# A change to a kernel

A Trainium2 kernel in raw Bass. Each change is traced through the code before it is run; then its result is given, and at the end why.

## The inputs

The reference program's inputs, by name, type and shape:

~~~text
x: float32 [16, 128, 128]
ctx_1024: float32 [16, 77, 128]
g_xattn: float32 [1]
g_ffn: float32 [1]
L0_xattn_Wq_c: float32 [128, 128]
L0_xattn_bq_c: float32 [128]
L0_xattn_Wk_s: float32 [128, 128]
L0_xattn_bk_s: float32 [128]
L0_xattn_Wv_s: float32 [128, 128]
L0_xattn_bv_s: float32 [128]
L0_xattn_Wq_s: float32 [128, 128]
L0_xattn_bq_s: float32 [128]
L0_xattn_Wk_c: float32 [128, 128]
L0_xattn_bk_c: float32 [128]
L0_xattn_Wv_c: float32 [128, 128]
L0_xattn_bv_c: float32 [128]
L0_xattn_Wg: float32 [128, 256]
L0_xattn_bg: float32 [128]
L0_ffn_gate_w: float32 [8, 128]
L0_ffn_gate_b: float32 [8]
L0_ffn_w0: float32 [8, 256, 128]
L0_ffn_b0: float32 [8, 256]
L0_ffn_w1: float32 [8, 256, 128]
L0_ffn_b1: float32 [8, 256]
L0_ffn_w2: float32 [8, 128, 256]
L0_ffn_b2: float32 [8, 128]
~~~

## The kernel

This version passes the check below. Parts that the changes do not touch are left out, as marked.

~~~python
from contextlib import ExitStack
import concourse.bass as bass
from concourse import mybir
F32 = mybir.dt.float32
F32R = mybir.dt.float32r
BF16 = mybir.dt.bfloat16
I32 = mybir.dt.int32
ALU = mybir.AluOpType
ACT = mybir.ActivationFunctionType
AX = mybir.AxisListType.X
B = 16
L = 128
D = 128
S = 77
E = 8
H = 256
G = 2
# ... lines 18 to 24 stand in the diff
FAR = 1.0e30
# ... lines 26 to 36 stand in the diff
N_PACK = len(W_NAMES) * D + len(V_NAMES) + 2 * E
FIRST_W = 4
# ... lines 39 to 47 stand in the diff
            return stack.enter_context(nc.sbuf_tensor(name, shape, dt))
        def sem(name):
            return stack.enter_context(nc.semaphore(name))
        x_res = sb("x_res", [128, B, D])
# ... lines 52 to 58 stand in the diff
             [(n, i * D) for i, n in enumerate(W_NAMES[:FIRST_W])]
             + [(n, N_FIRST + i * D) for i, n in enumerate(W_NAMES[FIRST_W:])]}
        V = {n: pack[:, FIRST_W * D + i:FIRST_W * D + i + 1] for i, n in enumerate(V_NAMES)}
        o = FIRST_W * D + len(V_NAMES)
        gate_wT, gate_bB = pack[:, o:o + E], pack[:, o + E:o + 2 * E]
        ident = cst[:, C_ID:C_ID + 128]
        interpT = cst[0:S, C_IT:C_IT + L]
        A1T = sb("A1T", [128, D])
        A2T = sb("A2T", [128, D])
        U1 = sb("U1", [128, D])
# ... lines 69 to 76 stand in the diff
        stat = sb("stat", [128, 2, B, 6])
        mv = sb("mv", [128, 2, B, 2])
        var = sb("var", [128, 2, B])
        rstd = sb("rstd", [128, 2, B])
        halfn = sb("halfn", [128, G])
        xln = sb("xln", [128, B, D])
        tT = sb("tT", [128, 2, G * L + G * S])
        Gs = sb("Gs", [128, 2, 2, G * S])
        sr = sb("sr", [128, NG, 2 * G])
        mx = sb("mx", [128, NG, 2 * G])
        tot = sb("tot", [128, NG, 2 * G])
        nb = sb("nb", [128, NG, 2 * G])
        rs = sb("rs", [128, NG, 2 * G])
        rcp = sb("rcp", [128, NG, 2 * G])
# ... lines 91 to 99 left out
        rows = sb("rows", [128, B, 2, ROW])
        x3T = sb("x3T", [128, 2, G * L])
        Q = 2 * G
        lg = sb("lg", [128, G, E])
        lg2 = sb("lg2", [128, G, E])
        m1 = sb("m1", [128, B])
        m2 = sb("m2", [128, B])
# ... lines 107 to 112 stand in the diff
        pos = sb("pos", [128, NG, 2, G], I32)
        end_i = sb("end_i", [1, E], I32)
        nbk_i = sb("nbk_i", [E, 1], I32)
        nbk = sb("nbk", [E, 1])
        bcum = sb("bcum", [E, 1])
        cmp = sb("cmp", [E, NBLK])
        es = sb("es", [1, 2, NBLK])
# ... lines 120 to 145 stand in the diff
        s_fold = sem("fold_products")
        s_folded = sem("folded_weights")
# ... lines 148 to 151 left out
        s_mixp, s_gate, s_mix, s_mT, s_x2 = sem("mix_products"), sem("gate_tanh"), sem("mix"), sem("mix_T"), sem("x2")
# ... lines 153 to 161 left out
        s_scat = sem("scattered")
        s_cnt, s_end, s_padw = sem("counts"), sem("list_ends"), sem("pads_written")
# ... lines 164 to 186 stand in the diff
            if 0 <= g < NG:
                do(g)
        lg_ps = bank[7][:, 256:256 + G * E].rearrange("p (q e) -> p q e", q=G)
        rk_ps = bank[0][:, 416:416 + G * E]
        def four(table, engine, most):
            return nc.values_load_multi_w_load_instructions(
                table, engines=[engine], min_val=0, max_val=most,
                skip_runtime_bounds_check_because="the table's entries are made within these bounds")[1]
        def write_pads(eng, engine, e0):
            for e, n in enumerate(four(end_i[0:1, e0:e0 + 4], engine, (E - 1) * LIST + T), start=e0):
                eng.dma_start(xs[bass.ds(n, L), :], pad[:, e, :]).then_inc(s_padw, 16)
        def stage(do, j):
            if 0 <= j < NBLK:
                do(j)
        block = stack.enter_context(nc.Block())
# ... lines 202 to 208 stand in the diff
            sp.dma_start(x0[:, 0:G, :], xv[:, 0:G, :]).then_inc(s_x0, 16)
            sp.dma_start(pack[:, 0:N_FIRST], wpack[:, 0:N_FIRST]).then_inc(s_pack, 16)
            sp.dma_start(c_in[:, 0:Q, :], cv[:, 0:Q, :]).then_inc(s_c[0], 16)
            sp.dma_start(x0[:, G:Q, :], xv[:, G:Q, :]).then_inc(s_x[0], 16)
            sp.dma_start(pack[:, N_FIRST:N_PACK], wpack[:, N_FIRST:N_PACK]).then_inc(s_pack2, 16)
            sp.dma_start(x_res[:, Q:2 * Q, :], xv[:, Q:2 * Q, :]).then_inc(s_x[1], 16)
# ... lines 215 to 251 stand in the diff
            pool.memset(one16[:, :], 1.0).then_inc(s_setup, 1)
            pool.memset(ones[:, :], 1.0).then_inc(s_setup, 1)
            pool.memset(P1[:, :, :, S:128], 0.0).then_inc(s_setup, 1)
            pool.memset(sr[:, :, :], 0.0).then_inc(s_setup, 1)
            pool.memset(mx[:, :, :], 0.0).then_inc(s_setup, 1)
# ... lines 257 to 263 stand in the diff
                                   ALU.pow).then_inc(done, 1)
            def Lpw(g):
# ... lines 266 to 268 left out
            def scatter_row(j, k):
                def scatter_batch(g):
                    if (j, k) == (0, 0):
                        if g == 0:
# ... lines 273 to 278 stand in the diff
                return scatter_batch
            pool.memset(pad[:, :, :], 0.0).then_inc(s_padz, 1)
            pool.wait_ge(s_pack, 16)
            for i, n in enumerate(("bq_c", "bq_s")):
                ins = pool.tensor_copy(bq_rep[:, i, :], V[n].to_broadcast([128, D]))
            ins.then_inc(s_bqr, 1)
# ... lines 285 to 290 stand in the diff
                step(Lpw, i)
# ... lines 292 to 315 stand in the diff
            act.wait_ge(s_fold, 2)
# ... lines 317 to 329 stand in the diff
                    act.activation(dst[:, :], bank[5][:, i * D:i * D + D], ACT.Copy).then_inc(s_folded, 1)
                act.activation(bth, bank[6][:, 0:1], ACT.Copy, scale=0.5).then_inc(s_folded, 1)
            def A2(g):
# ... lines 333 to 335 left out
                act.activation(tT[:, g % 2, :], bank[0][:, 0:G * L + G * S], ACT.Copy).then_inc(s_tT, 1)
            def A4(g):
# ... lines 338 to 341 left out
                act.activation(Gs[:, p, 0, :], bank[1][:, 0:G * S], ACT.Identity, bias=g1b).then_inc(s_gs, 1)
                act.activation(Gs[:, p, 1, :], bank[1][:, G * S:2 * G * S], ACT.Identity, bias=g2b).then_inc(s_gs, 1)
                act.activation(sr[0:S, g, G:2 * G], bank[1][0:S, 2 * G * S:2 * G * S + G], ACT.Identity,
                               bias=k2s[0:S, :], scale=SCALE).then_inc(s_gs, 1)
            def B2(g):
# ... lines 347 to 350 left out
                for j in range(G):
                    act.activation(P1[:, p, j, 0:S], bank[2][:, j * S:j * S + S], ACT.Exp, bias=nb[:, g, j:j + 1],
                                   scale=SCALE, accum_out=rs[:, g, j:j + 1])
                for j in range(G):
                    ins = act.activation(P2[:, p, j, :], bank[2][0:S, 256 + j * L:256 + j * L + L], ACT.Exp,
                                         bias=nb[0:S, g, G + j:G + j + 1], scale=SCALE,
                                         accum_out=rs[0:S, g, G + j:G + j + 1])
                ins.then_inc(s_exp, 1)
            def B5(g):
# ... lines 360 to 362 left out
                act.activation(PT[:, g % 2, :, :, :].rearrange("p a b c -> p (a b c)"), bank[3][:, :],
                               ACT.Copy).then_inc(s_ptc, 1)
            def B7(g):
# ... lines 366 to 368 left out
                act.activation(TT[:, g % 2, :, :].rearrange("p a b -> p (a b)"), bank[4][:, :], ACT.Copy).then_inc(s_tt, 1)
            def C2(g):
                p = g % 2
                act.wait_ge(s_mixp, g + 1)
# ... lines 373 to 379 stand in the diff
                act.wait_ge(s_rows, g + 1)
                act.activation(rows[:, G * g:G * g + G, 1, 0:D], rows[:, G * g:G * g + G, 0, 0:D], ACT.Copy).then_inc(s_copy, 1)
            def D5(g):
                act.wait_ge(s_x3p, g + 1)
# ... lines 384 to 389 stand in the diff
                step(A4, i - 1)
                step(A2, i)
                step(C2, i - 4)
                step(B5, i - 3)
# ... lines 394 to 427 stand in the diff
                did("link", ins)
                after("link")
            at = {}
            def did(name, ins, signal=s_v):
                counted[signal] = counted.get(signal, 0) + 1
                ins.then_inc(signal, 1)
                at[name] = (signal, counted[signal])
            counted = {}
            def after(name):
                dve.wait_ge(*at[name])
            def batches(g):
                return range(G * g, G * g + G)
            def stats(n, g):
                for j in batches(g):
                    ins = dve.bn_stats(stat[:, n, j, :], x_res[:, j, :])
                did(("stats", n), ins)
            def aggregate(n, g):
                after(("stats", n))
                for j in batches(g):
                    ins = dve.bn_aggr(mv[:, n, j, :], stat[:, n, j, :])
                did(("mean_var", n, g), ins)
            def variance(n, g, done):
                after(("mean_var", n, g))
                dve.tensor_scalar(var[:, n, G * g:G * g + G], mv[:, n, G * g:G * g + G, 1], EPS, None,
                                  ALU.add).then_inc(done, 1)
# ... lines 453 to 459 left out
            def Lap(g):
                dve.wait_ge(s_rstd1, g + 1)
                for j in batches(g):
                    ins = dve.tensor_scalar(xln[:, j, :], x_res[:, j, :], mv[:, 0, j, 0:1], rstd[:, 0, j:j + 1],
                                            ALU.subtract, ALU.mult)
                ins.then_inc(s_xln, 1)
            def B1a(g):
                dve.wait_ge(s_sc, g + 1)
                dve.tensor_reduce(mx[:, g, 0:G], bank[2][:, 0:G * S].rearrange("p (g s) -> p g s", g=G), AX, ALU.max)
                did("max", dve.tensor_reduce(mx[0:S, g, G:2 * G], bank[2][0:S, 256:512].rearrange("p (g s) -> p g s", g=G),
                                             AX, ALU.max))
# ... lines 471 to 477 stand in the diff
                after("row_max")
                dve.tensor_tensor(nb[:, g, :], sr[:, g, :], tot[:, g, :], ALU.subtract).then_inc(s_nb, 1)
            def B3a(g):
                dve.wait_ge(s_exp, g + 1)
                did("inverse", dve.reciprocal(rcp[:, g, :], rs[:, g, :]))
            def B3b(g):
                p = g % 2
                after("inverse")
                for j in range(G):
                    dve.tensor_scalar(P1[:, p, j, 0:S], P1[:, p, j, 0:S], rcp[:, g, j:j + 1], None, ALU.mult)
                for j in range(G):
                    ins = dve.tensor_scalar(P2[:, p, j, :], P2[:, p, j, :], rcp[0:S, g, G + j:G + j + 1], None, ALU.mult)
                ins.then_inc(s_prob, 1)
            def C3a(g):
                p = g % 2
                dve.wait_ge(s_gate, g + 1)
                did("dif", dve.scalar_tensor_tensor(dif[:, p, :], bank[5][:, 0:256], V["bv_s"], s2c[:, p, :],
                                                    ALU.add, ALU.subtract))
            def C3b(g):
                p = g % 2
                after("dif")
                did("gd", dve.scalar_tensor_tensor(gd[:, p, :], th[:, p, :], 1.0, dif[:, p, :], ALU.add, ALU.mult))
            def C3c(g):
                p = g % 2
                after("gd")
                if g >= 2:
                    dve.wait_ge(s_mT, g - 1)
                dve.scalar_tensor_tensor(mix[:, p, :], gd[:, p, :], 0.5, s2c[:, p, :],
                                         ALU.mult, ALU.add).then_inc(s_mix, 1)
# ... lines 507 to 528 left out
            def largest(k, g):
                return (m1, m2)[k][:, G * g:G * g + G]
# ... lines 531 to 536 left out
                    did("largest", dve.tensor_reduce(largest(k, g), logits[k], AX, ALU.max))
                return largest_logit
            def R_equal(k):
                def which_are_largest(g):
                    after("largest")
                    did("equal", dve.tensor_tensor(eq[:, :, :], logits[k], batch_spread(largest(k, g)), ALU.is_equal))
                return which_are_largest
            def R_key(g):
                after("equal")
                did("key", dve.tensor_tensor(key[:, :, :], eq[:, :, :], expert_row(cst[:, C_REV:C_REV + E]), ALU.mult))
            def R_first(g):
                after("key")
                did("first", dve.tensor_reduce(km[:, :], key[:, :, :], AX, ALU.max))
            def R_onehot(k):
                def first_of_equals(g):
                    after("first")
                    did(("onehot", k), dve.tensor_tensor(oh[:, k, :, :], key[:, :, :], batch_spread(km[:, :]), ALU.is_equal))
                return first_of_equals
            def R_mask(g):
                after(("onehot", 0))
                did("masked", dve.scalar_tensor_tensor(lg2[:, :, :], oh[:, 0, :, :], -FAR, lg[:, :, :], ALU.mult, ALU.add))
            def R_both(g):
                after(("onehot", 1))
                did("both", dve.tensor_tensor(hot[:, g, 0:G, :], oh[:, 0, :, :], oh[:, 1, :, :], ALU.add), s_oh)
            def R_count(g):
                after("both")
                after("counts")
                with nc.allow_low_precision(reason="whole numbers below 256"):
                    did("counts", dve.tensor_reduce(hot[:, g + 1, G, :], hot[:, g, :, :].rearrange("p q e -> p e q"),
                                                    AX, ALU.add), s_cntg)
            def R_place(g):
                dve.wait_ge(s_rank, g + 1)
                ranks = rk_ps.rearrange("p (a x) -> p a x", a=1).to_broadcast([128, 2, G * E])
                did("place", dve.tensor_tensor(prod[:, :, :, :].rearrange("p k q e -> p k (q e)"),
                                               oh[:, :, :, :].rearrange("p k q e -> p k (q e)"), ranks, ALU.mult), s_rkr)
            def R_pos(g):
# ... lines 573 to 590 stand in the diff
                    set_destinations()
                step(Lst, i)
# ... lines 593 to 596 left out
                step(Lap, i - 1)
                step(R_onehot(0), i - 8)
# ... lines 599 to 604 stand in the diff
                step(R_key, i - 8)
                step(Dap, i - 7)
# ... lines 607 to 611 left out
                step(C3c, i - 6)
                step(R_count, i - 8)
# ... lines 614 to 619 stand in the diff
                step(R_logits, i - 7)
                step(B1c, i - 3)
# ... lines 622 to 629 stand in the diff
            dve.tensor_scalar(nbk[:, :], nbk_i[:, :], cst[0:E, C_LIST:C_LIST + 1], None, ALU.subtract).then_inc(s_tabv, 1)
            dve.wait_ge(s_tab, 1)
            link(dve.tensor_copy(bcum[:, :], bank[3][0:E, 1:2]))
            dve.tensor_scalar(cmp[:, :], cst[0:E, C_JS:C_JS + NBLK], bcum[:, 0:1], None, ALU.is_ge).then_inc(s_tabv, 1)
# ... lines 634 to 699 stand in the diff
            bqr_c, bqr_s = bq_rep[:, 0, :], bq_rep[:, 1, :]
            pe.matmul(bank[4][:, 0:D], W["Wk_s"], W["Wq_c"], start=True, stop=True)
# ... lines 702 to 704 left out
            for i, (a, b) in enumerate(((W["Wq_c"], V["bk_s"]), (W["Wk_c"], V["bq_s"]), (W["Wq_s"], V["bk_c"]),
# ... lines 706 to 708 left out
            def fold_gate():
# ... lines 710 to 714 left out
                pe.matmul(bank[6][:, 0:1], ident, V["bg"], start=False, stop=True).then_inc(s_fold, 1)
            issued = {"transposes": 0, "ranks": 0}
            def A1(g):
# ... lines 718 to 720 left out
                if g == 0:
                    pe.wait_ge(s_cst, 16)
# ... lines 723 to 726 left out
                for j in range(G):
                    pe.transpose(bank[0][:, G * L + j * S:G * L + j * S + S], c_in[:, G * g + j, :], cst[0:S, C_ID:C_ID + S])
                for j in range(G):
                    ins = pe.transpose(bank[0][:, j * L:j * L + L], xln[:, G * g + j, :], ident)
                ins.then_inc(s_tp, 1)
# ... lines 732 to 738 stand in the diff
                cT = tT[:, p, G * L:G * L + G * S]
                pe.matmul(bank[1][:, 0:G * S], A1T[:, :], cT, start=True, stop=True)
                pe.matmul(bank[1][:, G * S:2 * G * S], A2T[:, :], cT, start=True, stop=True)
                for j in range(G):
                    ins = pe.matmul(bank[1][0:S, 2 * G * S + j:2 * G * S + j + 1], cT[:, j * S:j * S + S], u2,
                                    start=True, stop=True)
                ins.then_inc(s_g, 1)
            def A5(g):
# ... lines 747 to 751 left out
                pe.matmul(bank[2][:, 0:G * S], U1[:, :], cT, start=True, stop=False, skip_group_check=True)
                for j in range(G):
                    pe.matmul(bank[2][:, j * S:j * S + S], tT[:, p, j * L:j * L + L], Gs[:, p, 0, j * S:j * S + S],
                              start=False, stop=(j == G - 1), skip_group_check=True)
# ... lines 756 to 759 left out
            def B4(g):
# ... lines 761 to 764 left out
                for j in range(G):
                    pe.transpose(bank[3][:, j * L:j * L + L], P1[:, p, j, :], ident)
# ... lines 767 to 779 left out
                ins.then_inc(s_t, 1)
# ... lines 781 to 787 stand in the diff
                    pe.wait_ge(s_x2, g)
# ... lines 789 to 793 left out
            def C4(g):
                p = g % 2
                pe.wait_ge(s_mix, g + 1)
                for j in range(G):
                    ins = pe.transpose(bank[6][:, 256 + j * L:256 + j * L + L], mix[:, p, j * L:j * L + L], ident)
                ins.then_inc(s_mT, 1)
            def D4(g):
# ... lines 801 to 804 left out
                for j in range(G):
                    ins = pe.transpose(bank[7][:, j * L:j * L + L], rows[:, G * g + j, 0, 0:D], ident)
# ... lines 807 to 813 left out
            def R2(g):
# ... lines 815 to 824 left out
                for j in range(G - 1):
                    pe.matmul(R[:, j + 1:G, :], one16[:, :], hot[:, g, j:j + 1, :].to_broadcast([128, G - 1 - j, E]),
                              start=False, stop=False, skip_group_check=True)
                pe.matmul(R, lt16[:, :], hot[:, g, 0:G, :], start=False, stop=True, skip_group_check=True).then_inc(s_rank, 1)
            for i in range(NG + LAG):
# ... lines 830 to 841 left out
            pe.wait_ge(s_cntg, NG)
            pe.matmul(bank[3][0:E, 0:1], hot[:, NG, G, :], one16[:, 0:1], start=True, stop=True)
            pe.matmul(bank[3][0:1, 8:8 + E], one16[:, 0:1], hot[:, NG, G, :], start=True, stop=True).then_inc(s_cnt, 1)
            pe.wait_ge(s_tabv, 1)
            pe.wait_ge(s_end, 1)
            pe.matmul(bank[3][0:E, 1:2], cst[0:E, C_UT:C_UT + E], nbk[:, :], start=True, stop=True).then_inc(s_tab, 1)
            pe.wait_ge(s_tabv, 2)
            pe.matmul(bank[3][0:1, 16:16 + NBLK], ones[0:E, 0:1], cmp[:, :], start=True, stop=True)
            pe.matmul(bank[3][0:1, 16 + NBLK:16 + 2 * NBLK], nbk[:, :], cmp[:, :], start=True, stop=True).then_inc(s_tab, 1)
            for _ in range(OPENERS):
                pe.matmul(bank[0][:, 0:128], one16[:, :], one16[:, :], start=True, stop=True)
            expert = [None] * NTAB
            def load_expert(j):
                if j == 0:
                    pe.wait_ge(s_table, 1)
# ... lines 857 to 895 stand in the diff
    from concourse.bass_utils import run_bass_kernel_spmd
    a = {k: np.asarray(v) for k, v in inputs.items()}
    f = np.float32
    def xa(n):
        return a["L0_xattn_" + n]
    def col(v):
        return np.broadcast_to(v.reshape(-1, 1), (128, 1))
    wgT = xa("Wg").T
    wpack = np.concatenate(
        [xa("Wq_c"), xa("Wk_s"), xa("Wq_s"), xa("Wk_c")]
        + [col(xa(n)) for n in ("bq_c", "bk_s", "bq_s", "bk_c", "bv_s", "bv_c", "bg")]
# ... lines 907 to 915 stand in the diff
    lo = np.floor(at).astype(np.int32)
    w = at - lo.astype(f)
    for i in range(L):
        consts[lo[i], C_IT + i] += f(1) - w[i]
        consts[min(lo[i] + 1, S - 1), C_IT + i] += w[i]
    consts[:, C_LT:C_LT + 128] = np.triu(np.ones((128, 128)), 1)
    consts[0:E, C_UT:C_UT + E] = np.triu(np.ones((E, E)))
    consts[:, C_REV:C_REV + E] = E - np.arange(E)
    consts[:, C_BASE:C_BASE + E] = np.arange(E) * (LIST // L)
# ... lines 925 to 933 stand in the diff
    for name, v in feeds.items():
        v = np.ascontiguousarray(v)
        arrays[f"in_{name}"] = v
        args.append(nc.dram_tensor(f"in_{name}", v.shape, mybir.dt.from_np(v.dtype), kind="ExternalInput").ap())
    out = nc.dram_tensor("out", (B, L, D), F32, kind="ExternalOutput").ap()
    flamingo_kernel(nc, *args, out)
    r = run_bass_kernel_spmd(nc, [arrays], core_ids=[0])
    return r.results[0]["out"]
~~~

## The check

Each version is built for the chip and then run in the instruction-level simulator with its race detector on. The run must end, and the outputs must be finite and agree with the reference within bounds. A version can fail by a data race, a semaphore race, a deadlock, NaN or inf, wrong values, a read of memory that it has not written, or a refusal by the build. The simulator fills memory that was never written with NaN and refuses most reads of bytes that still belong to an earlier tile.

## Change 1, to the kernel above

~~~diff
--- before.py
+++ after.py
@@ -18,7 +18,6 @@
 NG = B // G
 NQ = NG // 2
 T = B * L
-CHUNKS = [(0, 2), (2, 4), (4, 8), (8, 12), (12, 14), (14, 16)]
 SCALE = 1.0 / float(D) ** 0.5
 EPS = 1e-5
 OPENERS = 80
@@ -26,11 +25,12 @@
 LIST = T + L
 NBLK = 2 * T // L + E - 1
 NTAB = (NBLK + 3) // 4 * 4
-NX = 8
+AHEAD = 12
+NW = 6
+WROW = 2 * H + 4
 IDLE = E - 1
 ROW = D + 4
 XS_ROWS = E * LIST + IDLE * L
-Y_ROWS = 2 * T + (E + IDLE) * L
 W_NAMES = ["Wq_c", "Wk_s", "Wq_s", "Wk_c", "Wv_s", "Wv_c", "WvT_s", "WvT_c", "WgT_1", "WgT_2"]
 V_NAMES = ["bq_c", "bk_s", "bq_s", "bk_c", "bv_s", "bv_c", "bg", "g_x", "g_f"]
 LAG = 8
@@ -39,9 +39,8 @@
 N_FIRST = FIRST_W * D + len(V_NAMES) + 2 * E
 C_ID, C_IT, C_LT, C_UT, C_REV, C_BASE, C_JS, C_LIST = 0, 128, 256, 384, 392, 400, 408, 408 + NBLK
 N_CONST = C_LIST + E
-def flamingo_kernel(nc, x, ctx_in, wpack, w01, w2, b01, b2, consts, dests, pads, out):
+def flamingo_kernel(nc, x, ctx_in, wpack, w01, w2, b2, consts, dests, pads, out):
     xs = nc.dram_tensor("xs_lists", (XS_ROWS, ROW), F32).ap()
-    ys = nc.dram_tensor("y_rows", (Y_ROWS, D), F32).ap()
     stack = ExitStack()
     with stack:
         def sb(name, shape, dt=F32):
@@ -52,7 +51,7 @@
         c_in = sb("c_in", [S, B, D])
         pack = sb("pack", [128, N_PACK])
         cst = sb("cst", [128, N_CONST])
-        dest = sb("dest", [128, 2, B], I32)
+        dest = sb("dest", [128, B], I32)
         pad = sb("pad", [128, E + IDLE, ROW])
         pad_i = sb("pad_i", [128, E + IDLE])
         W = {n: pack[:, o:o + D] for n, o in
@@ -69,8 +68,8 @@
         AG1T = sb("AG1T", [128, D])
         AG2T = sb("AG2T", [128, D])
         bq_rep = sb("bq_rep", [128, 2, D])
-        vec = sb("vec", [128, 8])
-        g1b, g2b, u2, k1s, k2s, bth, tgx, tgf = (vec[:, i:i + 1] for i in range(8))
+        vec = sb("vec", [128, 10])
+        g1b, g2b, u2, k1s, k2s, bth, tgx, tgf, half_p, half_m = (vec[:, i:i + 1] for i in range(10))
         lt16 = sb("lt16", [128, 128], BF16)
         one16 = sb("one16", [128, 128], BF16)
         ones = sb("ones", [128, 8])
@@ -107,6 +106,8 @@
         eq = sb("eq", [128, G, E])
         key = sb("key", [128, G, E])
         km = sb("km", [128, G])
+        gap = sb("gap", [128, NG, G])
+        lean = sb("lean", [128, NG, G])
         oh = sb("oh", [128, 2, G, E])
         hot = sb("hot", [128, NG + 1, G + 1, E], BF16)
         prod = sb("prod", [128, 2, G, E])
@@ -120,26 +121,18 @@
         e_i = sb("e_i", [1, NTAB], I32)
         off = sb("off", [1, NBLK])
         r_i = sb("r_i", [1, NTAB], I32)
-        wd = sb("wd", [128, 4, B])
-        w01_f = sb("w01_f", [128, E, 2 * H])
-        w01_h = sb("w01_h", [128, E, 2 * H], F32R)
-        w01_l = sb("w01_l", [128, E, 2 * H], F32R)
+        before_i = sb("before_i", [1, NTAB], I32)
+        wb = sb("wb", [128, NW, WROW])
         w2_f = sb("w2_f", [128, E, 2, D])
-        b01_B = sb("b01_B", [128, E, 2 * H])
         b2_B = sb("b2_B", [128, E, D])
-        xb = sb("xb", [128, NX, ROW])
-        xh = sb("xh", [128, 2, 128], F32R)
-        xl = sb("xl", [128, 2, 128], F32R)
-        sl = sb("sl", [128, 2, H])
-        hb = sb("hb", [128, 2, 2 * H])
-        ab = sb("ab", [128, 2, H])
-        aT = sb("aT", [128, 2, H])
-        yb = sb("yb", [128, NX, D])
-        yin = sb("yin", [128, 2, B, D])
+        xb = sb("xb", [128, NBLK, ROW])
+        xT = sb("xT", [128, 2, 128])
+        sl = sb("sl", [128, 3, H])
+        aT = sb("aT", [128, 3, H])
+        yr = sb("yr", [128, 2, D])
+        yb = sb("yb", [128, NBLK, D])
         bank = [stack.enter_context(nc.psum_tensor(f"bank{i}", [128, 512], F32)) for i in range(8)]
-        s_pack, s_cst, s_dest, s_pad, s_w2, s_b01, s_b2 = (
-            sem("in_" + n) for n in "pack cst dest pad w2 b01 b2".split())
-        s_w01 = [sem(f"in_w01_{h}") for h in range(2)]
+        s_pack, s_cst, s_dest, s_pad, s_w2, s_b2 = (sem("in_" + n) for n in "pack cst dest pad w2 b2".split())
         s_x = [sem(f"in_x{q}") for q in range(NQ)]
         s_c = [sem(f"in_c{h}") for h in range(2)]
         s_setup = sem("setup_memsets")
@@ -164,23 +157,18 @@
         s_tab = sem("table_products")
         s_tabv = sem("table_steps")
         s_table = sem("tables_ready")
-        s_wsp = sem("w01_hi")
-        s_wsl = sem("w01_lo")
         s_x0 = sem("in_x_first_group")
         s_padm = sem("pads_made")
         s_padz = sem("pads_zero")
-        s_xb = [sem(f"block_in{b}") for b in range(NX)]
-        s_sc2 = [sem(f"block_out{b}") for b in range(NX)]
-        s_f1, s_f2, s_f3, s_f4, s_f5, s_f6 = (sem(n) for n in "blk_xT blk_hi blk_lo blk_h blk_silu blk_act".split())
-        s_f6a = sem("blk_h0")
-        s_f7, s_f8, s_f9, s_f10 = (sem(n) for n in "blk_aT blk_aT_in_sbuf blk_y blk_y_in_sbuf".split())
-        s_seen = sem("block_seen")
-        s_yin = [[sem(f"y_in{k}_{c}") for c in range(len(CHUNKS))] for k in range(2)]
-        s_y2 = sem("second_choice_weighted")
-        s_o1 = sem("first_choice_added")
-        s_fin = sem("final_rows")
-        s_out = sem("stored")
-        s_wts = sem("choice_weights")
+        s_xb = [sem(f"block_in{b}") for b in range(NBLK)]
+        s_wb = [sem(f"block_weights{b}") for b in range(NW)]
+        s_f1, s_f2, s_f4, s_f5, s_f6, s_f9, s_f10 = (
+            sem(n) for n in "blk_xT blk_xT_in_sbuf blk_h blk_silu blk_act blk_y blk_y_weighted".split())
+        s_yr = sem("blk_y_biased")
+        s_landed = sem("blocks_landed")
+        s_go = sem("block_may_land")
+        s_gap, s_lean, s_wts = sem("logit_gaps"), sem("gap_tanh"), sem("choice_weights")
+        s_pre = sem("x2_stored")
         s_v = sem("vector_step")
         s_a = sem("scalar_step")
         def step(do, g):
@@ -202,7 +190,9 @@
         xv = x.rearrange("b l d -> l b d")
         cv = ctx_in.rearrange("b l d -> l b d")
         ov = out.rearrange("b l d -> l b d")
-        yv = ys[0:2 * T, :].rearrange("(k b l) d -> l k b d", k=2, b=B)
+        orows = out.rearrange("b l d -> (b l) d")
+        def h_bank(j, h):
+            return bank[2 + 2 * (j % 2) + h]
         @block.sync
         def _(sp):
             x0 = x_res[:, 0:Q, :]
@@ -215,37 +205,45 @@
             sp.dma_start(c_in[:, Q:B, :], cv[:, Q:B, :]).then_inc(s_c[1], 16)
             for q in range(2, NQ):
                 sp.dma_start(x_res[:, q * Q:q * Q + Q, :], xv[:, q * Q:q * Q + Q, :]).then_inc(s_x[q], 16)
-            sp.dma_start(w01_f[:, 0:E // 2, :], w01[:, 0:E // 2, :]).then_inc(s_w01[0], 16)
-            sp.dma_start(w01_f[:, E // 2:E, :], w01[:, E // 2:E, :]).then_inc(s_w01[1], 16)
             sp.dma_start(w2_f[:, :, :, :], w2).then_inc(s_w2, 16)
-            sp.dma_start(b01_B[:, :, :], b01.partition_broadcast(128)).then_inc(s_b01, 16)
             sp.dma_start(b2_B[:, :, :], b2.partition_broadcast(128)).then_inc(s_b2, 16)
-            sp.wait_ge(s_padm, 1)
-            sp.dma_start(xs[E * LIST:XS_ROWS, :].rearrange("(i p) d -> p i d", p=L),
-                         pad[:, E:E + IDLE, :]).then_inc(s_padw, 16)
+            for q in range(NQ):
+                sp.wait_ge(s_x2, 2 * q + 2)
+                sp.dma_start(ov[:, q * Q:q * Q + Q, :], x_res[:, q * Q:q * Q + Q, :]).then_inc(s_pre, 16)
             sp.wait_ge(s_end, 1)
             write_pads(sp, mybir.EngineType.SP, 0)
             sp.wait_ge(s_table, 1)
-            first_row = four(r_i[0:1, 0:4], mybir.EngineType.SP, XS_ROWS - L)
-            sp.wait_ge(s_padw, 16 * (E + 1))
+            expert = [None] * NTAB
+            def load_weights(j):
+                if j % 4 == 0:
+                    expert[j:j + 4] = four(e_i[0:1, j:j + 4], mybir.EngineType.SP, E - 1)
+                if j >= NW:
+                    sp.wait_ge(s_f6, 2 * (j - NW + 1))
+                sp.dma_start(wb[:, j % NW, :], w01[bass.ds(expert[j], 1), :, :].rearrange("a p n -> p (a n)")
+                             ).then_inc(s_wb[j % NW], 16)
+            def load_block(j):
+                if j % 4 == 0:
+                    first_row[j:j + 4] = four(r_i[0:1, j:j + 4], mybir.EngineType.SP, XS_ROWS - L)
+                sp.dma_start(xb[:, j, :], xs[bass.ds(first_row[j], L), :]).then_inc(s_xb[j], 16)
+            def permit(j):
+                before = sp.value_load(before_i[0:1, j:j + 1], min_val=16, max_val=16 * NBLK + 16)
+                sp.wait_ge(s_landed, before)
+                sp.sem_inc(s_go, 1)
+            first_row = [None] * NTAB
+            for j in range(NW):
+                load_weights(j)
+            sp.wait_ge(s_padw, 16 * E)
+            sp.wait_ge(s_landed, 16)
             sp.wait_ge(s_scat, 16 * 2 * B)
-            def load_block(j):
-                sp.dma_start(xb[:, j % NX, :], xs[bass.ds(first_row[j % 4], L), :]).then_inc(s_xb[j % NX], 16)
+            for j in range(AHEAD):
+                load_block(j)
+            sp.wait_ge(s_pre, 16 * NQ)
             for j in range(NBLK):
-                if j % 4 == 0 and j > 0:
-                    first_row = four(r_i[0:1, j:j + 4], mybir.EngineType.SP, XS_ROWS - L)
-                if j >= NX:
-                    sp.wait_ge(s_sc2[j % NX], 16 * (j // NX))
-                load_block(j)
-            for b in range(NX):
-                sp.wait_ge(s_sc2[b], 16 * len(range(b, NBLK, NX)))
-            for c, (first, end) in enumerate(CHUNKS):
-                for k in (1, 0):
-                    sp.dma_start(yin[:, k, first:end, :], yv[:, k, first:end, :]).then_inc(s_yin[k][c], 16)
-            for c, (first, end) in enumerate(CHUNKS):
-                sp.wait_ge(s_fin, c + 1)
-                sp.dma_start(ov[:, first:end, :], x_res[:, first:end, :]).then_inc(s_out, 16)
-            sp.wait_ge(s_out, 16 * len(CHUNKS))
+                stage(load_block, j + AHEAD)
+                stage(load_weights, j + NW)
+                stage(permit, j - 1)
+            permit(NBLK - 1)
+            sp.wait_ge(s_landed, 16 * (NBLK + 1))
         @block.gpsimd
         def _(pool):
             pool.memset(halfn[:, :], -0.5).then_inc(s_setup, 1)
@@ -257,7 +255,8 @@
             pool.memset(rs[:, :, :], 1.0).then_inc(s_setup, 1)
             pool.memset(e_i[:, :], 0).then_inc(s_setup, 1)
             pool.memset(r_i[:, :], 0).then_inc(s_setup, 1)
-            pool.wait_ge(s_setup, 9)
+            pool.memset(before_i[:, :], 16).then_inc(s_setup, 1)
+            pool.wait_ge(s_setup, 10)
             def power(n, g, have, done):
                 pool.wait_ge(have, g + 1)
                 pool.tensor_tensor(rstd[:, n, G * g:G * g + G], var[:, n, G * g:G * g + G], halfn[:, :],
@@ -273,6 +272,7 @@
                             pool.wait_ge(s_dst, 1)
                         pool.wait_ge(s_pos, g + 1)
                         pool.wait_ge(s_copy, g + 1)
+                        pool.wait_ge(s_wts, g + 1)
                     pool.indirect_dma_start(
                         xs, bass.IndirectOffsetOnAxis(ap=pos[:, g, k, j:j + 1], axis=0),
                         rows[:, G * g + j, k, :], None).then_inc(s_scat, 16)
@@ -285,6 +285,9 @@
             pool.wait_ge(s_pad, 16)
             pool.wait_ge(s_padz, 1)
             pool.tensor_copy(pad[:, :, D:D + 1].rearrange("p i a -> p (i a)"), pad_i[:, :]).then_inc(s_padm, 1)
+            pool.wait_ge(s_padm, 1)
+            pool.dma_start(xs[E * LIST:XS_ROWS, :].rearrange("(i p) d -> p i d", p=L),
+                           pad[:, E:E + IDLE, :]).then_inc(s_landed, 16)
             for i in range(NG + LAG):
                 step(scatter_row(0, 0), i - 8)
                 step(scatter_row(0, 1), i - 8)
@@ -292,24 +295,26 @@
                 step(Dpw, i - 6)
                 step(scatter_row(1, 0), i - 8)
                 step(scatter_row(1, 1), i - 8)
-            def scatter(j, b):
+            for j in range(NBLK):
+                pool.wait_ge(s_go, j + 1)
                 pool.wait_ge(s_f10, j + 1)
-                pool.sem_inc(s_seen, 1)
                 pool.indirect_dma_start(
-                    ys, bass.IndirectOffsetOnAxis(ap=xb[:, b, D:D + 1].bitcast(I32), axis=0),
-                    yb[:, b, :], None).then_inc(s_sc2[b], 16)
-            for j in range(NBLK):
-                scatter(j, j % NX)
+                    orows, bass.IndirectOffsetOnAxis(ap=xb[:, j, D:D + 1].bitcast(I32), axis=0),
+                    yb[:, j, :], None, bounds_check=T - 1, oob_is_err=False,
+                    compute_op=ALU.add).then_inc(s_landed, 16)
         @block.scalar
         def _(act):
             act.dma_start(cst[:, :], consts).then_inc(s_cst, 16)
-            act.dma_start(dest[:, :, :], dests).then_inc(s_dest, 16)
+            act.dma_start(dest[:, :], dests).then_inc(s_dest, 16)
             act.dma_start(pad_i[:, :], pads).then_inc(s_pad, 16)
             act.wait_ge(s_cst, 16)
             act.activation(lt16[:, :], cst[:, C_LT:C_LT + 128], ACT.Copy).then_inc(s_folded, 1)
             act.wait_ge(s_pack, 16)
             act.activation(tgx, V["g_x"], ACT.Tanh).then_inc(s_folded, 1)
             act.activation(tgf, V["g_f"], ACT.Tanh).then_inc(s_folded, 1)
+            act.wait_ge(s_folded, 3)
+            act.activation(half_p, tgf, ACT.Copy, scale=0.5)
+            act.activation(half_m, tgf, ACT.Copy, scale=-0.5).then_inc(s_folded, 1)
             act.wait_ge(s_fold, 1)
             for i, dst in enumerate((A1T, A2T, U1)):
                 act.activation(dst[:, :], bank[4][:, i * D:i * D + D], ACT.Copy).then_inc(s_folded, 1)
@@ -317,13 +322,10 @@
             for i, (dst, sc) in enumerate(((g1b, 1.0), (g2b, 1.0), (u2, 1.0), (k1s, SCALE), (k2s, SCALE))):
                 ins = act.activation(dst, bank[2][:, i:i + 1], ACT.Copy, scale=sc)
                 ins.then_inc(s_folded, 1)
-            act.wait_ge(s_folded, 11)
-            act.wait_ge(s_setup, 9)
+            act.wait_ge(s_folded, 12)
+            act.wait_ge(s_setup, 10)
             act.activation(sr[:, :, 0:G], k1s.rearrange("p (a b) -> p a b", a=1).to_broadcast([128, NG, G]),
                            ACT.Copy).then_inc(s_folded, 1)
-            def round_weights(e):
-                act.wait_ge(s_w01[e // (E // 2)], 16)
-                act.activation(w01_h[:, e, :], w01_f[:, e, :], ACT.Copy).then_inc(s_wsp, 1)
             def copy_gate():
                 act.wait_ge(s_fold, 3)
                 for i, dst in enumerate((AG1T, AG2T)):
@@ -373,7 +375,7 @@
                 if g >= 2:
                     act.wait_ge(s_mix, g - 1)
                 if g == 0:
-                    act.wait_ge(s_folded, 15)
+                    act.wait_ge(s_folded, 16)
                 act.activation(s2c[:, p, :], bank[5][:, 256:512], ACT.Identity, bias=V["bv_c"])
                 act.activation(th[:, p, :], bank[6][:, 0:256], ACT.Tanh, bias=bth, scale=0.5).then_inc(s_gate, 1)
             def Dcp(g):
@@ -384,6 +386,9 @@
                 if g >= 2:
                     act.wait_ge(s_lg, g - 1)
                 act.activation(x3T[:, g % 2, :], bank[7][:, 0:256], ACT.Copy).then_inc(s_x3T, 1)
+            def Wth(g):
+                act.wait_ge(s_gap, g + 1)
+                act.activation(lean[:, g, :], gap[:, g, :], ACT.Tanh, scale=0.5).then_inc(s_lean, 1)
             for i in range(NG + LAG):
                 if i == 3:
                     copy_gate()
@@ -394,34 +399,23 @@
                 step(D5, i - 5)
                 step(Dcp, i - 5)
                 step(B7, i - 3)
+                step(Wth, i - 6)
                 step(B2, i - 1)
-            for e in range(E):
-                round_weights(e)
-            act.wait_ge(s_wts, 1)
-            act.activation(wd[:, 1, :], wd[:, 0, :], ACT.Exp).then_inc(s_wts, 1)
             act.wait_ge(s_end, 1)
             act.wait_ge(s_padm, 1)
             write_pads(act, mybir.EngineType.Activation, 4)
             act.preload_act_table(ACT.Silu)
             def F2(j):
                 act.wait_ge(s_f1, j + 1)
-                act.activation(xh[:, j % 2, :], bank[j % 2][:, 0:128], ACT.Copy).then_inc(s_f2, 1)
+                act.activation(xT[:, j % 2, :], bank[j % 2][:, 0:128], ACT.Copy).then_inc(s_f2, 1)
             def F5(j):
-                act.wait_ge(s_f6a, j + 1)
-                act.activation(sl[:, j % 2, :], hb[:, j % 2, H:2 * H], ACT.Silu).then_inc(s_f5, 1)
-            def F8(j):
-                act.wait_ge(s_f7, j + 1)
-                act.activation(aT[:, j % 2, :], bank[4 + j % 2][:, 0:H], ACT.Copy).then_inc(s_f8, 1)
-            for k in range(-3, NBLK + 1):
+                for h in range(2):
+                    act.wait_ge(s_f4, 2 * j + h + 1)
+                    act.activation(sl[:, j % 3, h * 128:h * 128 + 128], h_bank(j, h)[:, 128:256],
+                                   ACT.Silu, bias=wb[:, j % NW, 2 * H + 2 + h:2 * H + 3 + h]).then_inc(s_f5, 1)
+            for k in range(-3, NBLK):
                 stage(F2, k + 3)
                 stage(F5, k + 1)
-                stage(F8, k)
-            act.wait_ge(s_wts, 3)
-            for c, (first, end) in enumerate(CHUNKS):
-                act.wait_ge(s_yin[1][c], 16)
-                for t in range(first, end):
-                    ins = act.activation(yin[:, 1, t, :], yin[:, 1, t, :], ACT.Copy, scale=wd[:, 1, t:t + 1])
-                ins.then_inc(s_y2, 1)
         @block.vector
         def _(dve):
             def link(ins):
@@ -471,7 +465,7 @@
             def B1b(g):
                 after("max")
                 if g == 0:
-                    dve.wait_ge(s_folded, 12)
+                    dve.wait_ge(s_folded, 13)
                 dve.wait_ge(s_gs, 3 * (g + 1))
                 did("row_max", dve.scalar_tensor_tensor(tot[:, g, :], mx[:, g, :], SCALE, sr[:, g, :], ALU.mult, ALU.add))
             def B1c(g):
@@ -573,18 +567,25 @@
                 after("place")
                 with nc.allow_low_precision(reason="whole numbers below 2**24, summed in float32"):
                     dve.tensor_reduce(pos[:, g, :, :], prod[:, :, :, :], AX, ALU.add).then_inc(s_pos, 1)
-            def weight_rest(e):
-                dve.wait_ge(s_wsp, e + 1)
-                dve.tensor_tensor(w01_l[:, e, :], w01_f[:, e, :], w01_h[:, e, :].bitcast(F32),
-                                  ALU.subtract).then_inc(s_wsl, 1)
-            dve.wait_ge(s_setup, 9)
+            def W_gap(g):
+                after("largest")
+                dve.tensor_tensor(gap[:, g, :], largest(0, g), largest(1, g), ALU.subtract).then_inc(s_gap, 1)
+            def W_rows(g):
+                dve.wait_ge(s_lean, g + 1)
+                if g == 0:
+                    dve.wait_ge(s_folded, 4)
+                for k, half in enumerate((half_p, half_m)):
+                    ins = dve.tensor_scalar(rows[:, G * g:G * g + G, k, D + 1:D + 2].rearrange("p b a -> p (b a)"),
+                                            lean[:, g, :], half, half_p, ALU.mult, ALU.add)
+                ins.then_inc(s_wts, 1)
+            dve.wait_ge(s_setup, 10)
             def set_destinations():
                 dve.wait_ge(s_cst, 16)
                 did("counts", dve.tensor_copy(hot[:, 0, G, :], cst[:, C_BASE:C_BASE + E]))
                 dve.wait_ge(s_dest, 16)
                 for k in range(2):
-                    dve.tensor_copy(rows[:, :, k, D:D + 1].bitcast(I32).rearrange("p b a -> p (b a)"), dest[:, k, :])
-                    ins = dve.memset(rows[:, :, k, D + 1:ROW], 0.0)
+                    dve.tensor_copy(rows[:, :, k, D:D + 1].bitcast(I32).rearrange("p b a -> p (b a)"), dest[:, :])
+                    ins = dve.memset(rows[:, :, k, D + 2:ROW], 0.0)
                 ins.then_inc(s_dst, 1)
             for i in range(NG + LAG):
                 if i == 3:
@@ -599,6 +600,7 @@
                 step(Dva, i - 7)
                 step(R_mask, i - 8)
                 step(R_max(1), i - 8)
+                step(W_gap, i - 8)
                 step(B3a, i - 4)
                 step(R_equal(1), i - 8)
                 step(B3b, i - 4)
@@ -614,6 +616,7 @@
                 step(B1a, i - 3)
                 step(Lva, i)
                 step(R_place, i - 8)
+                step(W_rows, i - 8)
                 step(B1b, i - 3)
                 step(R_pos, i - 8)
                 step(C5, i - 6)
@@ -622,8 +625,6 @@
                 step(R_max(0), i - 7)
                 step(Dst, i - 6)
                 step(R_equal(0), i - 7)
-            link(dve.tensor_tensor(wd[:, 0, :], m2[:, :], m1[:, :], ALU.subtract))
-            dve.sem_inc(s_wts, 1)
             dve.wait_ge(s_cnt, 1)
             dve.tensor_copy(end_i[:, :], bank[3][0:1, 8:8 + E]).then_inc(s_end, 1)
             link(dve.tensor_scalar(nbk_i[:, :], bank[3][0:E, 0:1], 1.0 / L, (L - 1.0) / L - 0.498, ALU.mult, ALU.add))
@@ -634,66 +635,37 @@
             dve.wait_ge(s_tab, 2)
             link(dve.tensor_copy(es[:, :, :].rearrange("p a j -> p (a j)"), bank[3][0:1, 16:16 + 2 * NBLK]))
             dve.tensor_scalar(e_i[:, 0:NBLK], es[:, 0, :], E - 1.0, None, ALU.min)
+            dve.tensor_scalar(before_i[:, 0:NBLK], es[:, 1, :], 16.0, 16.0, ALU.mult, ALU.add)
             dve.tensor_scalar(off[:, :], es[:, 0, :], float(LIST), None, ALU.mult).then_inc(s_tabv, 1)
             dve.wait_ge(s_tabv, 3)
             link(dve.scalar_tensor_tensor(off[:, :], es[:, 1, :], -float(L), off[:, :], ALU.mult, ALU.add))
             link(dve.scalar_tensor_tensor(r_i[:, 0:NBLK], cst[0:1, C_JS:C_JS + NBLK], float(L), off[:, :], ALU.mult, ALU.add))
             dve.sem_inc(s_table, 1)
-            for e in range(0, E):
-                weight_rest(e)
-            dve.wait_ge(s_wts, 2)
-            link(dve.tensor_scalar(wd[:, 2, :], wd[:, 1, :], 1.0, None, ALU.add))
-            link(dve.reciprocal(wd[:, 3, :], wd[:, 2, :]))
-            link(dve.tensor_scalar(wd[:, 0, :], wd[:, 3, :], tgf, None, ALU.mult))
-            dve.tensor_tensor(wd[:, 1, :], wd[:, 1, :], wd[:, 0, :], ALU.mult).then_inc(s_wts, 1)
-            dve.wait_ge(s_b01, 16)
             dve.wait_ge(s_b2, 16)
             expert = [None] * NTAB
             def load_expert(j):
                 if j % 4 == 0:
                     expert[j:j + 4] = four(e_i[0:1, j:j + 4], mybir.EngineType.DVE, E - 1)
-            def F3(j):
-                p = j % 2
-                dve.wait_ge(s_f2, j + 1)
-                dve.tensor_tensor(xl[:, p, :], bank[p][:, 0:128], xh[:, p, :].bitcast(F32), ALU.subtract).then_inc(s_f3, 1)
-            def F6a(j):
-                p = j % 2
-                b01e = b01_B[:, bass.ds(expert[j], 1), :].rearrange("p a h -> p (a h)")
-                dve.wait_ge(s_f4, j + 1)
-                dve.tensor_tensor(hb[:, p, :], bank[2 + p][:, :], b01e, ALU.add).then_inc(s_f6a, 1)
-            def F6b(j):
-                p = j % 2
-                dve.wait_ge(s_f5, j + 1)
-                dve.tensor_tensor(ab[:, p, :], hb[:, p, 0:H], sl[:, p, :], ALU.mult).then_inc(s_f6, 1)
-            def F10(j):
+            def F6(j):
+                for h in range(2):
+                    dve.wait_ge(s_f5, 2 * j + h + 1)
+                    dve.scalar_tensor_tensor(aT[:, j % 3, h * 128:h * 128 + 128],
+                                             h_bank(j, h)[:, 0:128],
+                                             wb[:, j % NW, 2 * H + h:2 * H + h + 1],
+                                             sl[:, j % 3, h * 128:h * 128 + 128], ALU.add, ALU.mult).then_inc(s_f6, 1)
+            def F10a(j):
                 b2e = b2_B[:, bass.ds(expert[j], 1), :].rearrange("p a d -> p (a d)")
                 dve.wait_ge(s_f9, j + 1)
-                if j >= NX:
-                    dve.wait_ge(s_sc2[j % NX], 16 * (j // NX))
-                dve.tensor_tensor(yb[:, j % NX, :], bank[6 + j % 2][:, 0:D], b2e, ALU.add).then_inc(s_f10, 1)
-            for k in range(-3, NBLK + 2):
-                stage(F6b, k)
-                stage(load_expert, k + 1)
-                stage(F6a, k + 1)
-                stage(F10, k - 1)
-                stage(F3, k + 3)
-            def first_choice(c):
-                dve.wait_ge(s_yin[0][c], 16)
-                for t in range(*CHUNKS[c]):
-                    ins = dve.scalar_tensor_tensor(x_res[:, t, :], yin[:, 0, t, :], wd[:, 0, t:t + 1], x_res[:, t, :],
-                                                   ALU.mult, ALU.add)
-                did(("first", c), ins)
-            def second_choice(c):
-                first, end = CHUNKS[c]
-                after(("first", c))
-                dve.wait_ge(s_y2, c + 1)
-                dve.tensor_tensor(x_res[:, first:end, :], x_res[:, first:end, :], yin[:, 1, first:end, :],
-                                  ALU.add).then_inc(s_fin, 1)
-            for c in range(len(CHUNKS)):
-                first_choice(c)
-                if c >= 1:
-                    second_choice(c - 1)
-            second_choice(len(CHUNKS) - 1)
+                dve.tensor_tensor(yr[:, j % 2, :], bank[6 + j % 2][:, 0:D], b2e, ALU.add).then_inc(s_yr, 1)
+            def F10b(j):
+                dve.wait_ge(s_yr, j + 1)
+                dve.tensor_scalar(yb[:, j, :], yr[:, j % 2, :], xb[:, j, D + 1:D + 2], None,
+                                  ALU.mult).then_inc(s_f10, 1)
+            for k in range(0, NBLK + 2):
+                stage(load_expert, k - 1)
+                stage(F10a, k - 2)
+                stage(F6, k)
+                stage(F10b, k - 2)
         @block.tensor
         def _(pe):
             pe.wait_ge(s_pack, 16)
@@ -732,7 +704,7 @@
             def A3(g):
                 p = g % 2
                 if g == 0:
-                    pe.wait_ge(s_folded, 11)
+                    pe.wait_ge(s_folded, 12)
                 pe.wait_ge(s_tT, g + 1)
                 if g >= 1:
                     pe.wait_ge(s_gs, 3 * g)
@@ -781,7 +753,7 @@
             def C1(g):
                 p = g % 2
                 if g == 0:
-                    pe.wait_ge(s_folded, 15)
+                    pe.wait_ge(s_folded, 16)
                 pe.wait_ge(s_tt, g + 1)
                 if g >= 1:
                     pe.wait_ge(s_mix, g)
@@ -857,39 +829,34 @@
                 if j % 4 == 0:
                     expert[j:j + 4] = four(e_i[0:1, j:j + 4], mybir.EngineType.PE, E - 1)
             def F1(j):
-                pe.wait_ge(s_xb[j % NX], 16 * (j // NX + 1))
-                pe.transpose(bank[j % 2][:, 0:128], xb[:, j % NX, 0:D], ident).then_inc(s_f1, 1)
+                pe.wait_ge(s_xb[j], 16)
+                pe.transpose(bank[j % 2][:, 0:128], xb[:, j, 0:D], ident).then_inc(s_f1, 1)
             def F4(j):
-                p, e = j % 2, bass.ds(expert[j], 1)
+                pe.wait_ge(s_wb[j % NW], 16 * (j // NW + 1))
+                pe.wait_ge(s_f2, j + 1)
+                if j >= 2:
+                    pe.wait_ge(s_f6, 2 * j - 2)
+                for h in range(2):
+                    for n in (1, 0):
+                        w = wb[:, j % NW, n * H + h * 128:n * H + h * 128 + 128]
+                        ins = pe.matmul(h_bank(j, h)[:, n * 128:n * 128 + 128], w, xT[:, j % 2, :], start=True, stop=True)
+                    ins.then_inc(s_f4, 1)
+            def F9(j):
+                e = bass.ds(expert[j], 1)
                 if j == 0:
-                    pe.wait_ge(s_wsl, E)
                     pe.wait_ge(s_w2, 16)
-                pe.wait_ge(s_f3, j + 1)
-                wh = w01_h[:, e, :].rearrange("p a n -> p (a n)")
-                wl = w01_l[:, e, :].rearrange("p a n -> p (a n)")
-                pe.matmul(bank[2 + p][:, :], xh[:, p, :], wh, start=True, stop=False, skip_group_check=True)
-                pe.matmul(bank[2 + p][:, :], xh[:, p, :], wl, start=False, stop=False, skip_group_check=True)
-                pe.matmul(bank[2 + p][:, :], xl[:, p, :], wh, start=False, stop=True,
-                          skip_group_check=True).then_inc(s_f4, 1)
-            def F7(j):
-                p = j % 2
-                pe.wait_ge(s_f6, j + 1)
+                if j >= 2:
+                    pe.wait_ge(s_yr, j - 1)
                 for h in range(2):
-                    ins = pe.transpose(bank[4 + p][:, h * 128:h * 128 + 128], ab[:, p, h * 128:h * 128 + 128], ident)
-                ins.then_inc(s_f7, 1)
-            def F9(j):
-                p, e = j % 2, bass.ds(expert[j], 1)
-                pe.wait_ge(s_f8, j + 1)
-                for h in range(2):
-                    ins = pe.matmul(bank[6 + p][:, 0:D], aT[:, p, h * 128:h * 128 + 128],
+                    pe.wait_ge(s_f6, 2 * j + h + 1)
+                    ins = pe.matmul(bank[6 + j % 2][:, 0:D], aT[:, j % 3, h * 128:h * 128 + 128],
                                     w2_f[:, e, h, :].rearrange("p a n -> p (a n)"), start=(h == 0), stop=(h == 1))
                 ins.then_inc(s_f9, 1)
             for k in range(-3, NBLK + 1):
                 stage(F4, k + 1)
                 stage(F9, k - 1)
                 stage(F1, k + 3)
-                stage(load_expert, k + 2)
-                stage(F7, k)
+                stage(load_expert, k)
 def kernel(**inputs):
     import numpy as np
     import concourse.bacc as bacc
@@ -907,9 +874,9 @@
         + [col(a["g_xattn"]), col(a["g_ffn"]), a["L0_ffn_gate_w"].T,
            np.broadcast_to(a["L0_ffn_gate_b"].reshape(1, E), (128, E))]
         + [xa("Wv_s"), xa("Wv_c"), xa("Wv_s").T, xa("Wv_c").T, wgT[0:D], wgT[D:2 * D]], axis=1)
-    w01 = np.concatenate([a["L0_ffn_w0"].transpose(2, 0, 1), a["L0_ffn_w1"].transpose(2, 0, 1)], axis=2)
+    w01 = np.concatenate([a["L0_ffn_w0"].transpose(0, 2, 1), a["L0_ffn_w1"].transpose(0, 2, 1)]
+                         + [a["L0_ffn_" + n].reshape(E, 2, 128).transpose(0, 2, 1) for n in ("b0", "b1")], axis=2)
     w2 = a["L0_ffn_w2"].reshape(E, D, 2, 128).transpose(3, 0, 2, 1)
-    b01 = np.concatenate([a["L0_ffn_b0"], a["L0_ffn_b1"]], axis=1)
     consts = np.zeros((128, N_CONST), f)
     consts[:, C_ID:C_ID + 128] = np.eye(128)
     at = np.clip((np.arange(L, dtype=f) + f(0.5)) * f(S / L) - f(0.5), f(0), f(S - 1))
@@ -925,9 +892,9 @@
     consts[0:E, C_LIST] = np.arange(E) * (LIST // L)
     consts[:, C_JS:C_JS + NBLK] = np.arange(NBLK)
     tok = np.arange(B)[None, :] * L + np.arange(128)[:, None]
-    dests = np.stack([tok, T + tok], axis=1).astype(np.int32)
-    pads = (2 * T + np.arange(E + IDLE)[None, :] * L + np.arange(128)[:, None]).astype(np.int32).view(f)
-    feeds = {"x": a["x"], "ctx_in": a["ctx_1024"], "wpack": wpack, "w01": w01, "w2": w2, "b01": b01,
+    dests = tok.astype(np.int32)
+    pads = (T + np.arange(E + IDLE)[None, :] * L + np.arange(128)[:, None]).astype(np.int32).view(f)
+    feeds = {"x": a["x"], "ctx_in": a["ctx_1024"], "wpack": wpack, "w01": w01, "w2": w2,
              "b2": a["L0_ffn_b2"], "consts": consts, "dests": dests, "pads": pads}
     nc = bacc.Bacc("TRN2", target_bir_lowering=False, num_devices=1)
     arrays, args = {}, []
~~~

### Trace

1. The hunks, in the diff's order.
- Constants: `CHUNKS`, `NX`, `Y_ROWS` go; `AHEAD=12`, `NW=6`, `WROW=516` come. NBLK is 32+7=39, NTAB is 40.
- Buffers: `ys`, `w01_*`, `b01_B`, `yin`, `wd`, `hb`, `ab` go; `wb` (6 slots), `xb` and `yb` (39 slots), `xT`, `sl[3]`, `aT[3]`, `yr[2]`, `gap`, `lean`, `before_i` come; `vec` grows to 10 columns.
- Semaphores: `s_xb` (39), `s_wb` (6), `s_yr`, `s_landed`, `s_go`, `s_gap`, `s_lean`, `s_pre`.
- SP: stores x2 to `out`, loads weights per block, permits scatters.
- Pool: one more setup memset, idle pads moved here, scatter-add into `orows`.
- ACT: `half_p`, `half_m`, `Wth`, new `F2`/`F5`; `s_folded` counts move by one.
- DVE: `W_gap`, `W_rows`, `before_i`, `F6`, `F10a`, `F10b`.
- PE: `F1`, `F4`, `F9` reshaped, `load_expert(k)` later. Host: layouts.

2. Do the counts agree? `s_folded`: lt16 1, tgx 2, tgf 3, half_m 4, three folds 7, five vectors 12, `sr` 13, AG1T and AG2T 15, bth 16. The waits say 3, 4, 12, 13, 16. Setup gains the `before_i` memset, and waits go from 9 to 10. `half_p` has no increment, but the ScalarE queue is strict FIFO per the Trainium skill's PSUM page, and `half_m` behind it carries the increment. `half_*` read `tgf` after `act.wait_ge(s_folded, 3)`. The counts close.

3. Layout. `w01` becomes (E, D, 256+256+2+2) = (8,128,516), which is WROW. `F4` uses column n*256+h*128: n=0 is w0, n=1 is w1. The output is [hidden, token], so b0 and b1 are per-partition columns 512+h and 514+h; `F6` and `F5` name exactly these. `aT` is then already the lhsT of `F9`, and `w2_f[:, e, h, :]` has hidden on partitions. Silu stays on the w1 half. Values agree.

4. Weights. sigmoid(m1-m2) = 0.5+0.5·tanh(gap/2). `W_rows` gives half_p·lean+half_p and half_m·lean+half_p, scaled by tgf: both choices right. Column D+1 is no longer cleared by the memset, which starts at D+2; `W_rows` writes it and `pool.wait_ge(s_wts, g + 1)` guards the scatter. Pad rows have 0 there from the pad memset.

5. Can `Wth` deadlock ACT? It stands at ACT trip g+6 and waits for `W_gap(g)` at DVE trip g+8. For g=0: ACT trip 6 ends with `B2(5)`, which already waits on `B1c(5)`, late in DVE trip 8. `W_gap(0)` stands earlier in that trip, so the new wait asks no more of DVE than the next one did. `W_rows(0)` in trip 8 needs ACT trip 6 up to `Wth`. That includes `D5(1)`, hence `Dap(1)`, which is in DVE trip 8 ahead of `R_place` and `W_rows`. `A2(6)` needs `Lap(6)`, trip 7. `C2(2)` needs mix steps of trip 7. For g=7, ACT trip 13 has only tail work, and `W_gap(7)` in trip 15 needs nothing later from ACT. Some wait lines of PE are left out; the printed order shows no cycle.

6. Removed `sp.wait_ge(s_padm, 1)`: does `write_pads(sp, ...)` read `pad` too early? Pool now waits on `s_padm` before its loop, and `Lpw` is issued after. DVE's `Lap` waits on `s_rstd1`, and `s_end` follows every `Lap`. SP waits on `s_end`, so the pad bytes are ordered. Idle pads signal `s_landed`, and SP waits 16 on it before any block load; no scatter can add to it yet because `s_go` is still 0.

7. PE tail. k=-3: `F1(0)`; -2: `F1(1)`; -1: `F4(0)`, `F1(2)`; 0: `F4(1)`, `F1(3)`, `load_expert(0)`. The `s_table` wait now stands behind `F4(0)`, which writes banks 2 and 3, and bank 3 held the table products that DVE reads. But `F1(0)` waits on `s_xb[0]`, and that DMA was issued after `sp.wait_ge(s_table, 1)`. `F9(0)` at k=1 uses `expert[0]` loaded at k=0; `F9(4)` at k=5 uses the load at k=4; `F9(38)` runs at k=39. On DVE, `F10a(0)` at k=2 follows `load_expert(0)` at k=1; `F10a(38)` is at k=40.

8. Reuse of buffers, middle block j=10.
- Banks: `F4(10)` waits `s_f6 >= 18`, so `F6(8)` is done with banks 2 and 3. ACT and DVE meet a half-bank only one after the other, by `s_f4` and `s_f5`; PE writes the other bank meanwhile.
- `xT`: `F2(10)` waits on `F1(10)`, issued after `F4(8)`; MATMULs complete in program order per the Trainium skill's TensorE page.
- Banks 0/1: `F1(10)` follows `F4(8)`, which waited `s_f2 >= 9`.
- `sl[1]`: `F5(10)` follows `F4(10)`, hence `F6(8)`, later than `F6(7)`.
- `aT[1]`: its reader `F9(7)` is in PE trip 8, and `F4(10)` in trip 9, so `s_f4` then `s_f5` covers it.
- Bank 6: `F9(10)` waits `s_yr >= 9`, `F10a(8)`.
- `wb[4]`: `load_weights(16)` waits `s_f6 >= 22`, both halves of block 10, past `F4` and `F5`.
- `yr`: written and read on DVE in order, with `s_yr` between write and read.

9. Does the SP loop hang? At j=0 it needs `s_f6 >= 2`, which needs only blocks and weights already issued. `permit(j-1)` needs earlier blocks landed, all permitted before. `yb` and `xb` have a slot per block, so neither buffer makes compute wait on scatters. The last `permit(38)` precedes the wait 16·40.

10. Scatter-add ordering. The Trainium skill's DMA page says another write between an accumulate's read and write is lost, so rows shared by experts need full completion. `es[:,1,j]` is the blocks of all lists ending at or before j, so `before` = 16+16·start. For the first block j0 of a list the wait is 16+16·j0; only j0 scatters have been allowed by `s_go`, so the count can be met only by all of them landing in full. This answers the warning about in-flight DMAs sharing a semaphore. A mid-list block repeats a value already passed, and overlaps only with its own list, where each token occurs once. Pads and idle rows index T and up and fall out by `bounds_check=T - 1`. The base x2 is ordered by `sp.wait_ge(s_pre, 16 * NQ)`.

11. Tables. `before_i` is written after the `es` link, before `s_table`; its largest value is 640, the declared bound. Space shrinks. `F6` and `F10a` take one PSUM tensor input each, within the VectorE rule.

12. Weighing: no fault found. The riskiest access is the overlapped accumulate into `out`, closed by `sp.wait_ge(s_landed, before)` with `s_go`. What remains is whether the detector accepts same-list accumulates in flight and mid-list waits on the shared count. The forecast is a pass.

Verdict before the run: it passes the check (chance of passing: 77 in 100).

### Result

The version passed the check.

## Why change 1 passed

A near version failed with a data race:

~~~text
PsumBankConflict: PSUM bank conflict (core 0): DVE READ(bank2) and the earlier Activation READ(bank2) both use PSUM bank 2, partitions 0-31, and nothing orders them: the earlier instruction is Activation instruction #149 and engine DVE is only synchronized with Activation instructions through #148.
Prior Instruction I-1814 : ACT Activation out=[dt.float32@sl_set+128:[[768, 128], [1, 128]]] in=[dt.float32@bank2_set+384:[[512, 128], [1, 128]], dt.float32@wb_set+515:[[3096, 128], [1, 1]], 1, 0] func=ActivationFunctionType.Silu  update:S[blk_silu]++1
[cut]
~~~

From that version to this one (the hunks that bear on the fault; 2 others are left out):

~~~diff
--- before.py
+++ after.py
@@ -192,4 +192,6 @@
         ov = out.rearrange("b l d -> l b d")
         orows = out.rearrange("b l d -> (b l) d")
+        def h_bank(j, h):
+            return bank[2 + 2 * (j % 2) + h]
         @block.sync
         def _(sp):
@@ -408,7 +410,7 @@
                 act.activation(xT[:, j % 2, :], bank[j % 2][:, 0:128], ACT.Copy).then_inc(s_f2, 1)
             def F5(j):
-                act.wait_ge(s_f4, j + 1)
                 for h in range(2):
-                    act.activation(sl[:, j % 3, h * 128:h * 128 + 128], bank[2 + j % 3][:, H + h * 128:H + h * 128 + 128],
+                    act.wait_ge(s_f4, 2 * j + h + 1)
+                    act.activation(sl[:, j % 3, h * 128:h * 128 + 128], h_bank(j, h)[:, 128:256],
                                    ACT.Silu, bias=wb[:, j % NW, 2 * H + 2 + h:2 * H + 3 + h]).then_inc(s_f5, 1)
             for k in range(-3, NBLK):
@@ -649,5 +651,5 @@
                     dve.wait_ge(s_f5, 2 * j + h + 1)
                     dve.scalar_tensor_tensor(aT[:, j % 3, h * 128:h * 128 + 128],
-                                             bank[2 + j % 3][:, h * 128:h * 128 + 128],
+                                             h_bank(j, h)[:, 0:128],
                                              wb[:, j % NW, 2 * H + h:2 * H + h + 1],
                                              sl[:, j % 3, h * 128:h * 128 + 128], ALU.add, ALU.mult).then_inc(s_f6, 1)
@@ -833,17 +835,20 @@
                 pe.wait_ge(s_wb[j % NW], 16 * (j // NW + 1))
                 pe.wait_ge(s_f2, j + 1)
-                for q in (2, 3, 0, 1):
-                    ins = pe.matmul(bank[2 + j % 3][:, q * 128:q * 128 + 128], wb[:, j % NW, q * 128:q * 128 + 128],
-                                    xT[:, j % 2, :], start=True, stop=True)
-                ins.then_inc(s_f4, 1)
+                if j >= 2:
+                    pe.wait_ge(s_f6, 2 * j - 2)
+                for h in range(2):
+                    for n in (1, 0):
+                        w = wb[:, j % NW, n * H + h * 128:n * H + h * 128 + 128]
+                        ins = pe.matmul(h_bank(j, h)[:, n * 128:n * 128 + 128], w, xT[:, j % 2, :], start=True, stop=True)
+                    ins.then_inc(s_f4, 1)
             def F9(j):
                 e = bass.ds(expert[j], 1)
                 if j == 0:
                     pe.wait_ge(s_w2, 16)
-                if j >= 3:
-                    pe.wait_ge(s_yr, j - 2)
+                if j >= 2:
+                    pe.wait_ge(s_yr, j - 1)
                 for h in range(2):
                     pe.wait_ge(s_f6, 2 * j + h + 1)
-                    ins = pe.matmul(bank[5 + j % 3][:, 0:D], aT[:, j % 3, h * 128:h * 128 + 128],
+                    ins = pe.matmul(bank[6 + j % 2][:, 0:D], aT[:, j % 3, h * 128:h * 128 + 128],
                                     w2_f[:, e, h, :].rearrange("p a n -> p (a n)"), start=(h == 0), stop=(h == 1))
                 ins.then_inc(s_f9, 1)
~~~

The place most easily broken is the hand-over of one block's two hidden halves from ScalarE to VectorE. `F6` starts half 0 after `dve.wait_ge(s_f5, 2 * j + h + 1)`, that is after the first Silu only, while the second Silu may still be reading PSUM.

In the near version both halves lay in `bank[2 + j % 3]`. The message shows it: Activation #149 reads `bank2_set+384`, with bias column 515, so it is half 1. DVE, synchronized only through #148, reads bank 2 in the same quadrant. The message does not print the DVE instruction; it is likely `F6` with h=0.

The passing version has `return bank[2 + 2 * (j % 2) + h]`: for j=0, half 0 is in bank 2 and half 1 in bank 3. `F5` and `F6` both address through it. For reuse, `pe.wait_ge(s_f6, 2 * j - 2)` holds `F4(2)` until `s_f6` is 2, when both halves of block 0 have been read. `F4` signals once per half, so `F5` can start half 0 while PE writes the other bank.

The rule comes from the message and the Trainium skill's PSUM page: two engines on one bank and quadrant collide, reads against reads included. The simulator pass does not itself prove the chip.

The trace in hindsight. The forecast was right. Step 8 decided it: "ACT and DVE meet a half-bank only one after the other", with `s_f6 >= 18` for block 10, which recounts. Step 12 ranked the accumulate above this hand-over.

Step 11 is false in "its largest value is 640". `cmp` counts only lists with `bcum` at most j, so `es[:, 1, j]` is at most 38 and `before_i` at most 16+608=624; 640 is the declared bound.

Step 5 leans on left-out lines of `B2` and `D4`, step 6 on the body of `Lpw`. The pass settles the doubt about whether the detector accepts same-list accumulates and mid-list waits on `s_landed`.

To carry over. When a change lets VectorE start on part of a PSUM result while ScalarE still reads another part, check that the parts lie in different banks (or quadrants), since disjoint columns of one bank still collide.
